# A change to a kernel

A Trainium2 kernel in raw Bass. Each change is traced through the code before it is run; then its result is given, and at the end why.

## The inputs

From the reference program:

~~~python
kernel_name = 'mk_seq_postln_d1_jaxref_r4_95c1f3'
~~~

The reference program's inputs, by name, type and shape:

~~~text
L0_attn_x: float32 [8, 1024, 256]
L0_attn_w_q: float32 [256, 256]
L0_attn_s_q: float32 []
L0_attn_b_q: float32 [256]
L0_attn_w_k: float32 [256, 256]
L0_attn_s_k: float32 []
L0_attn_b_k: float32 [256]
L0_attn_w_v: float32 [256, 256]
L0_attn_s_v: float32 []
L0_attn_b_v: float32 [256]
L0_attn_w_o: float32 [256, 256]
L0_attn_s_o: float32 []
L0_attn_b_o: float32 [256]
L0_ffn_w_gate: float32 [704, 256]
L0_ffn_w_up: float32 [704, 256]
L0_ffn_w_down: float32 [256, 704]
~~~

## The kernel

This version passes the check below. Parts that the changes do not touch are left out, as marked.

~~~python
import itertools
import math
from contextlib import ExitStack
from dataclasses import dataclass
from typing import Callable
import concourse.bass as bass
from concourse import mybir
F32 = mybir.dt.float32
F32R = mybir.dt.float32r
BF16 = mybir.dt.bfloat16
ALU = mybir.AluOpType
ACT = mybir.ActivationFunctionType
AX = mybir.AxisListType
P = 128
BANK = 512
NB, S, H = 8, 1024, 256
T = NB * S
NH, D = 16, 16
I = 704
BLK = 16
HC = H // P
GH = 4
NG = NH // GH
AV = 32
GP = GH // 2
HALF = P // 2
PARTS_Q = (0, 0, 1)
PARTS_K = (0, 1, 0)
SLOTS = len(PARTS_Q)
DV = D + 1
NTILES = T // P
KR = SLOTS * D
KM = KR + 2
SCORE_ORDER = (1, 3, 0, 2)
ALONE_ORDER = (1, 0, 3, 2)
RING = 3
PR = 3
PAIRS = 3
LOADS = 16 * 4 * SLOTS
NGR = NB * NG
READY = NGR - NG - 1
QH = S // BANK
SB = 16
MU = GH * (S // P)
AHEAD = 6
LEAD = 2 * AHEAD
BQ = 32
ARRIVED = 16 * 2 * (P // BQ)
FILL = 3
TILES_RUN = NTILES + 9
EPS = 1e-5
STEP = 2.0 ** 22
BEND = (STEP / 6.0) ** 0.5
FLAT = STEP * 4.0 / 3.0
NUDGE = 1.0 - 2.0 ** -22
PRODUCTS = ((0, 0), (0, 1), (1, 0))
PROJECTED = ((0, 0), (1, 0), (0, 1))
MIDS = ((0.25, 0.5), (0.75, 0.5), (1.25, 0.5), (1.75, 0.5), (2.5, 1.0), (3.5, 1.0), (5.0, 2.0))
@dataclass
class Programs:
    sync: Callable
    gpsimd: Callable
    tensor: Callable
    scalar: Callable
    vector: Callable
class At:
    def __init__(self, r, k, unroll):
        self.r, self.k, self.u = r, k, unroll
    def plus(self, d):
        return At(self.r, self.k + d, self.u)
    def lin(self, a, c=0):
        return a * self.k + c if self.r is None else self.r * (a * self.u) + (a * self.k + c)
    def slot(self, n):
        return self.k % n
    def turn(self, n, a, c=0):
        if self.r is None:
            return a * (self.k // n) + c
        return self.r * (a * (self.u // n)) + (a * (self.k // n) + c)
    def ok(self, n):
        return self.r is not None or 0 <= self.k < n
def steps(eng, first, lo, hi, last, unroll):
    assert (hi - lo) % unroll == 0
    for k in range(first, lo):
        yield At(None, k, unroll)
    with eng.Fori(0, (hi - lo) // unroll, 1) as r:
        for j in range(unroll):
            yield At(r, lo + j, unroll)
    for k in range(hi, last):
        yield At(None, k, unroll)
def wait(eng, sem, n):
    if isinstance(n, int):
        if n > 0:
            eng.wait_ge(sem, n)
    else:
        assert n.min_val > 0
        eng.wait_ge(sem, n)
class Chain:
    def __init__(self, eng, sem, per_step, i):
        self.eng, self.sem, self.n, self.per, self.i = eng, sem, 0, per_step, i
    def __call__(self, ins):
        self.n += 1
        ins.then_inc(self.sem, 1)
        self.eng.wait_ge(self.sem, self.i.lin(self.per, self.n))
    def close(self):
        assert self.n == self.per, (self.n, self.per)
def max_tile_at(u):
    return u % 2, (u // 2) % GP, u // GH
def max_column(u):
    half, pair, t = max_tile_at(u)
    return (half * GP + pair) * (S // P) + t
class MaximaOut:
    def __init__(self, turned_rows, mrow, turned, parted, arrived):
        self.turned_rows, self.mrow, self.turned, self.parted, self.arrived = turned_rows, mrow, turned, parted, arrived
    def turn(self, nc, dve, negmax, i):
        wait(dve, self.parted, i.lin(2))
        nc.vector.transpose(self.turned_rows[:, :], negmax[:, i.slot(RING)]).then_inc(self.turned, 1)
    def part(self, nc, pool, i):
        pool.wait_ge(self.turned, i.lin(1, 1))
        wait(pool, self.arrived, i.lin(ARRIVED))
        nc.gpsimd.tensor_copy(self.mrow[:, 0], self.turned_rows[:, :]).then_inc(self.parted, 1)
        pool.wait_ge(self.parted, i.lin(2, 1))
        nc.gpsimd.tensor_tensor(self.mrow[:, 1], self.turned_rows[:, :], self.mrow[:, 0].bitcast(F32),
                                ALU.subtract).then_inc(self.parted, 1)
    def into_stack(self, sp, qs, i):
        sp.wait_ge(self.parted, i.lin(2, 2))
        for part in range(2):
            rows = qs[KR + part:P:HALF, i.slot(RING)].bitcast(F32).rearrange("a j (t b q) -> a (j t) b q", b=P // BQ,
                                                                             q=BQ)
            for b in range(P // BQ):
                sp.dma_start(rows[:, :, b, :], self.mrow[b * BQ:(b + 1) * BQ, part].bitcast(F32)
                             ).then_inc(self.arrived, 16)
def build(nc, x, w_q, s_q, b_q, w_k, s_k, b_k, w_v, s_v, b_v, w_o, s_o, b_o, w_gate, w_up, w_down, out):
    x_tok = x.rearrange("b s h -> (b s) h")
    out_tok = out.rearrange("b s h -> (b s) h")
    qk_dram = nc.dram_tensor("qk_parts", [2, 2, NB, H, S], F32, kind="Internal").ap()
    ctx_dram = nc.dram_tensor("ctx_raw", [NG, P, T], F32, kind="Internal").ap()
    rden_dram = nc.dram_tensor("rden", [NH, T], F32, kind="Internal").ap()
    ready_dram = nc.dram_tensor("ready", [READY, P, 2 * HC * 2 * P], F32, kind="Internal").ap()
    with ExitStack() as ctx:
        sb = lambda name, shape, dt=F32: ctx.enter_context(nc.sbuf_tensor(name, shape, dt))
        sem = lambda name: ctx.enter_context(nc.semaphore(name))
        local = lambda inner: lambda name, shape, dt=F32: inner.enter_context(nc.sbuf_tensor(name, shape, dt))
        ps = ctx.enter_context(nc.psum_tensor("ps", [P, 8, BANK], F32))
# ... lines 144 to 158 left out
        sums = sb("sums", [GH * SB, QH, BANK // SB])
        maxima_out = MaximaOut(turned_rows, mrow, sem("mrow_turned"), sem("mrow_parted"), sem("mrow_in"))
        qk_stored = [sem(f"qk_stored{j}") for j in range(2)]
        craw_ready = sem("craw_ready")
# ... lines 163 to 172 left out
        v_ready = sem("v_ready")
# ... lines 174 to 204 left out
            def _(sp):
                first.sync(sp)
                second.sync(sp)
                third.sync(sp, range(TILES_RUN))
            @block.gpsimd
            def _(pool):
                first.gpsimd(pool)
                second.gpsimd(pool)
                third.gpsimd(pool, range(TILES_RUN))
            @block.tensor
            def _(pe):
                first.tensor(pe)
                second.tensor(pe)
                third.tensor(pe, range(FILL, TILES_RUN))
            @block.scalar
            def _(act):
                first.scalar(act)
                second.scalar(act)
                third.scalar(act, range(FILL, TILES_RUN))
            @block.vector
            def _(dve):
                first.vector(dve)
                second.vector(dve)
                third.vector(dve, range(FILL, TILES_RUN))
def project(nc, sb, sem, x_tok, ws, ss, bs, ffn_ws, amax_w, rcp_w, scales_done, qk_dram, vals, ps, ident, wT, s_all, b_col, b_row, numbers, weights_in,
            qk_consts_in, vo_consts_in, qs, ks, stack_in, negmax, maxima_out, qk_stored, qk_float, v_ready):
    C = BANK
    NCH = T // C
    TJ = C // P
    MAX_FROM = S // C + 3
    MAX_PER = 4
    TURN = MAX_FROM + MU // MAX_PER
    LAST = NTILES - S // P
    MX, QK, VV = 2, 4, 6
# ... lines 239 to 266 left out
    max_psum = sem("max_psum0")
    max_read = sem("max_read0")
    max_whole = sem("max_whole0")
    def w_bank(m):
        return (MX, MX + 1, VV, MX)[m]
    def units(i):
        first = (i.k - MAX_FROM) * MAX_PER
        if i.k < MAX_FROM:
            return [None] * MAX_PER
        return [u if u < MU + LEAD else None for u in range(first, first + MAX_PER)]
    def unit_at(u):
        group, n = divmod(u, MU)
        return group, n // (2 * GP), (n // 2) % GP, n % 2
    def scale_job(i):
        return {MAX_FROM + 1: 0, MAX_FROM + 3: 1, NCH - 4: 2}.get(i.k)
    def staged(job):
        if job == 2:
            return stage[:, 0:HC * I]
        return stage[0:I // 8, :]
    def chunks():
        return (At(None, k, 2) for k in range(NCH))
    def load_chunk(eng, i):
        eng.dma_start(xin[:, i.slot(2)], x_tok[bass.ds(i.lin(C), C), :].rearrange("(j p) h -> p j h", p=P)
                      ).then_inc(x_in[i.slot(2)], 16)
    def sync(sp):
        def load_weights(m):
            sp.dma_start(w_nat[:, m], ws[m].rearrange("(c p) i -> p c i", p=P)).then_inc(weights_in[m], 16)
# ... lines 294 to 299 left out
        def first_groups(i):
            for group, first in ((0, S // C), (1, TURN - 4)):
                if i.k == first:
                    for n in range(S // C):
                        sp.wait_ge(qk_stored[n], 64)
                    sp.wait_ge(ones_ready, 2)
                if first <= i.k < first + len(PARTS_Q):
                    for side, stack in enumerate((qs, ks)):
                        load_stack(sp, At(None, group, RING), side, i.k - first, qk_dram, stack, stack_in)
        def stage_weights(job):
            if job is None:
                return
            wait(sp, scales_done, 3 * job)
            src = (ffn_ws[2].rearrange("(c p) i -> p c i", p=P) if job == 2
                   else ffn_ws[job].rearrange("(j p) h -> p j h", p=I // 8))
            dst = staged(job).rearrange("p (c i) -> p c i", c=src.shape[1])
            sp.dma_start(dst, src).then_inc(stage_in, 16)
# ... lines 317 to 327 left out
    def gpsimd(pool):
# ... lines 329 to 339 left out
        pool.wait_ge(ident_ready, 1)
        nc.gpsimd.memset(vals[:, 0:LAST, :, D:DV], 1.0).then_inc(v_ones, 1)
        for n, value in enumerate((EPS, -0.5, 1e-12, FLAT)):
            nc.gpsimd.memset(numbers[:, n:n + 1], value).then_inc(numbers_ready, 1)
        pool.wait_ge(v_ones, 1)
        pool.wait_ge(numbers_ready, 4)
        for half in range(2):
            top = half * HALF
            nc.gpsimd.memset(ks[top + P // 4:top + HALF, :, :, :].bitcast(F32), 1.0).then_inc(ones_ready, 1)
        pool.wait_ge(ones_ready, 2)
        pool.wait_ge(wT_psum, 4)
        nc.gpsimd.memset(vals[:, LAST:, :, D:DV], 1.0).then_inc(v_ones, 1)
        maxima_out.part(nc, pool, At(None, 0, RING))
    def tensor(pe):
        def weights_by_input(m):
            pe.wait_ge(weights_in[m], 16)
            if m == 3:
                pe.wait_ge(w_split, 1)
            for c in range(HC):
                for o in range(HC):
                    last = nc.tensor.transpose(ps[:, w_bank(m), c * H + o * P:c * H + (o + 1) * P],
                                               w_nat[:, m, o, c * P:(c + 1) * P], ident[:, :])
            last.then_inc(wT_psum, 1)
        def transpose_x(i):
            pe.wait_ge(x_in[i.slot(2)], i.turn(2, 16, 16))
            wait(pe, xT_ready, i.lin(1))
            for c in range(HC):
                for j in range(TJ):
                    last = nc.tensor.transpose(ps[:, c, j * P:(j + 1) * P],
                                               xin[:, i.slot(2), j, c * P:(c + 1) * P], ident[:, :])
            last.then_inc(xT_psum, 1)
        def max_unit(i, k):
# ... lines 372 to 375 left out
            if u % MU == 0:
                pe.wait_ge(stack_in[group], LOADS)
            wait(pe, max_read, u)
            for half in range(2):
                rows = slice(half * HALF, half * HALF + KR)
                last = nc.tensor.matmul(ps[:, MX + half, :], qs[rows, group, pair, t * P:(t + 1) * P],
                                        ks[rows, group, pair, bank * BANK:(bank + 1) * BANK],
                                        start=True, stop=True)
            last.then_inc(max_psum, 1)
        def queries_and_keys(i, m):
            wait(pe, qk_float, i.lin(4, m - 1))
            for n, (a, b) in enumerate(PROJECTED):
                if m == 0:
                    pe.wait_ge(x_split if b else xh_ready, i.lin(1, 1))
                x_half = xl if b else xh
                for c in range(HC):
                    last = nc.tensor.matmul(ps[:, QK + m % 2, :], wqk[:, a, m // 2, c, (m % 2) * P:(m % 2 + 1) * P],
                                            x_half[:, i.slot(2), c, :], start=n == 0 and c == 0,
                                            stop=n == len(PROJECTED) - 1 and c == HC - 1)
            last.then_inc(qk_psum, 1)
        def values(i, j):
            if j % 2 == 0:
                wait(pe, v_ready, i.lin(2, j // 2 - 1))
            for c in range(HC):
                last = nc.tensor.matmul(ps[:, VV + j // 2, (j % 2) * H:(j % 2 + 1) * H],
                                        xT[:, i.slot(2), c, j * P:(j + 1) * P], wT[:, 0, c, :],
                                        start=c == 0, stop=c == HC - 1)
            if j % 2 == 1:
                last.then_inc(v_psum, 1)
# ... lines 405 to 441 left out
    def scalar(act):
        def copy_xT(i):
            act.wait_ge(xT_psum, i.lin(1, 1))
            if i.plus(2).ok(NCH):
                load_chunk(act, i.plus(2))
            wait(act, v_psum, i.lin(2, -2))
            nc.scalar.activation(xh[:, i.slot(2)], ps[:, 0:2, :], ACT.Copy).then_inc(xh_ready, 1)
            nc.scalar.activation(xT[:, i.slot(2)], ps[:, 0:2, :], ACT.Copy).then_inc(xT_ready, 1)
        def copy_weights(m):
            act.wait_ge(wT_psum, m + 1)
            dst = wqk[:, 0, m] if m < 2 else wT[:, m - 2]
            nc.scalar.activation(dst, ps[:, w_bank(m), :].rearrange("p (c o) -> p c o", c=HC),
                                 ACT.Copy).then_inc(wT_ready, 1)
        def copy_qk(i, m):
            act.wait_ge(qk_psum, i.lin(4, m + 1))
            wait(act, qk_split, i.lin(4, m - 1))
            nc.scalar.activation(qf[:, m % 2], ps[:, QK + m % 2, :], ACT.Identity,
                                 bias=b_col[:, m // 2, m % 2:m % 2 + 1],
                                 scale=s_all[:, m // 2:m // 2 + 1])
            nc.scalar.activation(parts[:, i.slot(2), m, 0], ps[:, QK + m % 2, :], ACT.Identity,
                                 bias=b_col[:, m // 2, m % 2:m % 2 + 1],
                                 scale=s_all[:, m // 2:m // 2 + 1]).then_inc(qk_float, 1)
        copy_weights(0)
        copy_xT(At(None, 0, 2))
        copy_weights(1)
        copy_weights(2)
        for i in chunks():
            if i.k == 1:
                copy_weights(3)
            if 0 < i.k < NCH - 1:
                copy_xT(i.plus(1))
            wait(act, qk_stored[i.slot(2)], i.turn(2, 64))
            if i.k == 0:
                act.wait_ge(qk_consts_in[0], 32)
            copy_qk(i, 0)
            copy_qk(i, 1)
            if i.k == 0:
                copy_xT(i.plus(1))
                act.wait_ge(qk_consts_in[1], 32)
            copy_qk(i, 2)
            copy_qk(i, 3)
    def vector(dve):
        def take_max(i, k):
            u = units(i)[k]
            if u is not None:
                group, t, pair, bank = unit_at(u)
                dve.wait_ge(max_psum, u + 1)
                both = halfmax[:, group, bank].rearrange("p (a n) -> p a n", a=2)
                nc.vector.tensor_reduce(both[:, :, pair * (S // P) + t:pair * (S // P) + t + 1], ps[:, MX:MX + 2, :],
                                        AX.X, ALU.max, negate=True).then_inc(max_read, 1)
        def whole_max(group, tiles, done):
            whole, first, second = (a.rearrange("p (h t) -> p h t", t=S // P)[:, :, 0:tiles]
                                    for a in (negmax[:, group], halfmax[:, group, 0], halfmax[:, group, 1]))
            dve.wait_ge(max_read, done)
            nc.vector.tensor_tensor(whole, first, second, ALU.min).then_inc(max_whole, 1)
        def split_x(i):
            dve.wait_ge(xT_ready, i.lin(1, 1))
            nc.vector.tensor_tensor(xl[:, i.slot(2)], xT[:, i.slot(2)], xh[:, i.slot(2)].bitcast(F32),
                                    ALU.subtract).then_inc(x_split, 1)
        def split_weights(m):
            dve.wait_ge(wT_ready, m + 1)
            nc.vector.tensor_tensor(wqk[:, 1, m], ps[:, w_bank(m), :].rearrange("p (c o) -> p c o", c=HC),
                                    wqk[:, 0, m].bitcast(F32), ALU.subtract).then_inc(w_split, 1)
        def split_qk(i, m):
            p = parts[:, i.slot(2), m]
            dve.wait_ge(qk_float, i.lin(4, m + 1))
            nc.vector.tensor_tensor(p[:, 1], qf[:, m % 2], p[:, 0].bitcast(F32),
                                    ALU.subtract).then_inc(qk_split, 1)
        def weight_scales(job):
# ... lines 511 to 521 left out
            nc.vector.reciprocal(rcp_w[0:np_, job, 0:nb], amax_w[0:np_, job, 0:nb]).then_inc(scales_done, 1)
        def values(i, n):
            dve.wait_ge(v_psum, i.lin(2, n + 1))
            for j in (2 * n, 2 * n + 1):
                last = nc.vector.scalar_tensor_tensor(
                    out=vals[:, i.k * TJ + j, :, 0:D],
                    in0=ps[:, VV + n, (j % 2) * H:(j % 2 + 1) * H].rearrange("p (h d) -> p h d", d=D),
                    scalar=s_all[:, 2:3], in1=b_row[:, 0].rearrange("p (h d) -> p h d", d=D),
                    op0=ALU.mult, op1=ALU.add)
            last.then_inc(v_ready, 1)
        split_weights(0)
        split_x(At(None, 0, 2))
        split_weights(1)
        for i in chunks():
# ... lines 536 to 548 left out
            if i.k == NTILES // TJ - S // C:
                dve.wait_ge(wT_psum, 4)
            values(i, 0)
            take_max(i, 2)
            split_qk(i, 2)
# ... lines 554 to 556 left out
            split_qk(i, 3)
            values(i, 1)
            weight_scales(scale_job(i.plus(-1)))
        whole_max(1, LEAD // GH, MU + LEAD)
    return Programs(sync, gpsimd, tensor, scalar, vector)
def ffn_weight_jobs(wgu, wd):
    np_ = wgu.shape[0]
    return [(wgu[:, 0].rearrange("p j (n e) -> p (j n) e", e=BLK), np_, 8 * H // BLK),
            (wgu[:, 1].rearrange("p j (n e) -> p (j n) e", e=BLK), np_, 8 * H // BLK),
            (wd[:, :, :].rearrange("p c (n e) -> p (c n) e", e=BLK), P, HC * I // BLK)]
def invert_sums(nc, dve, i, sums, craw_stored, rden_ready):
    for qh in range(QH):
        dve.wait_ge(craw_stored[qh], i.lin(32, 32))
    nc.vector.reciprocal(sums[:, :, :], sums[:, :, :]).then_inc(rden_ready, 1)
def store_rden(sp, i, rden_dram, sums, rden_ready, rden_stored):
    sp.wait_ge(rden_ready, i.lin(1, 1))
    n = i.lin(1)
    for qh in range(QH):
        dst = rden_dram[bass.ds((n % NG) * GH, GH), bass.ds((n // NG) * S + qh * BANK, BANK)]
        sp.dma_start(dst.rearrange("h (s n) -> h s n", s=SB), sums[:, qh]).then_inc(rden_stored, 16)
def load_raw(sp, p, x_tok, ctx_dram, rden_dram, dst, loaded):
    raw = ctx_dram.rearrange("(c g) (h a) t -> c (g h) a t", c=HC, a=AV)[:, :, 0:D, :]
    rden = rden_dram.rearrange("(c h) t -> c h t", c=HC)
    tokens = bass.ds(p * 2 * P, 2 * P)
    for c in range(HC):
        sp.dma_start(dst[:, 0, c], raw[c, :, :, tokens]).then_inc(loaded, 16)
        sp.dma_start(dst[:, 2, c], rden[c, :, tokens].unsqueeze(1).to_broadcast([NH // HC, D, 2 * P])
                     ).then_inc(loaded, 16)
    sp.dma_start(dst[:, 1], x_tok[tokens, :].rearrange("(j p) h -> p j h", p=P)).then_inc(loaded, 16)
def load_ready(sp, p, ready_dram, pairs, pair_in):
    sp.dma_start(pairs[:, p % PAIRS, 0:2], ready_dram[p].rearrange("p (a c n) -> p a c n", a=2, c=HC)
                 ).then_inc(pair_in[p % PAIRS], 16)
def pair_loads(p):
    return sum(16 if q < READY else 80 for q in range(p % PAIRS, p + 1, PAIRS))
def load_stack(eng, i, side, j, qk_dram, stack, stack_in):
    n = i.slot(RING)
    groups = qk_dram[side].rearrange("t b (g j a d) n -> t (b g) a d j n", d=D, a=2, j=GP)
    part = (PARTS_Q, PARTS_K)[side][j]
    for half in range(2):
        src = groups[part, bass.ds(i.lin(1), 1), half].rearrange("x d j n -> (x d) j n")
        at = half * HALF + j * D
        eng.dma_start(stack[at:at + D, n].bitcast(F32), src).then_inc(stack_in[n], 16)
def load_stacks(eng, i, qk_dram, qs, ks, stack_in):
    for side, stack in enumerate((qs, ks)):
        for j in range(len(PARTS_Q)):
            load_stack(eng, i, side, j, qk_dram, stack, stack_in)
def attend(nc, sb, sem, room, qk_dram, vals, ctx_dram, rden_dram, ps, ident, ffn_ws, amax_w, rcp_w,
           scales_done, ffn_w_in, wguT, wdT, qs, ks, stack_in, negmax, maxima_out, qk_stored, qk_float, v_ready, wt_ready, wt_split, craw, sums,
           craw_ready, craw_stored, rden_ready, rden_stored, x_tok, ready_dram, passing, pairs, pair_in, passing_stored, b_row, fq, wd,
           wt_psum, numbers, spare, fill):
    KT = S // P
    ST = QH * KT
    SRING = 3
    MX, SC, PV = 0, 4, 7
    WB = I // 8
    FQ_PER_GROUP = 8
    FQ_STEPS = 6 * (2 * len(MIDS) + 5)
    prob = room[:, :].rearrange("p (r h n) -> p r h n", r=PR, h=GH)
    wgu = sb("wgu", [WB, 2, 8, H])
    max_psum = sem("max_psum")
    max_read = sem("max_read")
    score_psum = sem("score_psum")
    prob_ready = sem("prob_ready")
    pv_done = sem("pv_done")
    fq_chain = sem("fq_chain")
    passing_in = sem("passing_in")
    passing_ready = sem("passing_ready")
    def projections_done(eng):
        for j in range(2):
            eng.wait_ge(qk_stored[j], 64 * (T // BANK // 2))
        eng.wait_ge(v_ready, 2 * (T // BANK))
    BARE = (NGR - 1) * ST - AHEAD
    BARE_BANKS = (0, 2, 3, 4)
    WT = 5
    PIECES = 2
    FILL_PE = {(NGR - 1) * ST + 2: (1, 0), (NGR - 1) * ST + 3: (1, 1),
               (NGR - 1) * ST + 6: (2, 0), (NGR - 1) * ST + 7: (2, 1)}
    FILL_ACT = {(NGR - 1) * ST + 6: (1, 1), (NGR - 1) * ST + 8: (2, 2), (NGR - 1) * ST + 11: (2, 1)}
    def number(i, s):
        return i.k * ST + s
    def paired(i, s):
        return number(i, s) > BARE
    def score_order(i, s):
        return ALONE_ORDER if paired(i, s) else SCORE_ORDER
    def score_bank(i, s, n):
        if paired(i, s):
            return BARE_BANKS[((number(i, s) - BARE - 1) * GH + n) % len(BARE_BANKS)]
        return SC + (number(i, s) * GH + n) % SRING
    def prob_slot(i, s):
        return (i.k * ST + s) % PR
    def scores_due(i, s, n):
        return s * GH + n - (len(BARE_BANKS) if paired(i, s) else SRING) + 1
    def items():
        for g in range(1, NGR):
            for u in range(LEAD if g == 1 else 0, MU):
                yield g, u
    item = {which: n for n, which in enumerate(items())}
    def groups():
        return (At(None, k, RING) for k in range(-1, NGR))
    def maxima(i, s):
        if s < ST - AHEAD:
            return i.plus(1), 2 * (s + AHEAD)
        return i.plus(2), 2 * (s - (ST - AHEAD))
    def sync(sp):
        projections_done(sp)
        def store(i, qh):
            sp.wait_ge(craw_ready, i.lin(QH, qh + 1))
            n = i.lin(1)
            sp.dma_start(ctx_dram[bass.ds(n % NG, 1), :, bass.ds((n // NG) * S + qh * BANK, BANK)]
                         .rearrange("a p n -> (a p) n"), craw[:, qh]).then_inc(craw_stored[qh], 16)
            if qh == 0:
                wait(sp, rden_stored, i.lin(16 * QH))
            sp.dma_start(sums[:, qh], craw[D:P:AV, qh, :].rearrange("h (s n) -> h s n", s=SB)
                         ).then_inc(craw_stored[qh], 16)
        def load_passing(p):
            done = (p // (NG) + 1) * NG
            for qh in range(QH):
                sp.wait_ge(craw_stored[qh], 32 * done)
            sp.wait_ge(rden_stored, 16 * QH * done)
            wait(sp, passing_stored, 16 * p)
            load_raw(sp, p, x_tok, ctx_dram, rden_dram, passing, passing_in)
        def store_passing(p):
            sp.wait_ge(passing_ready, 2 * (p + 1))
            sp.dma_start(ready_dram[p].rearrange("p (a c n) -> p a c n", a=2, c=HC), passing[:, 0:2]
                         ).then_inc(passing_stored, 16)
        for i in groups():
            if i.ok(NGR - 2):
                wait(sp, pv_done, i.lin(ST))
                load_stacks(sp, i.plus(2), qk_dram, qs, ks, stack_in)
            if i.k == 0:
                for j in range(2):
                    sp.dma_start(wgu[:, j], ffn_ws[j].rearrange("(j p) h -> p j h", p=WB)).then_inc(ffn_w_in[j], 16)
                sp.dma_start(wd[:, :, :], ffn_ws[2].rearrange("(c p) i -> p c i", p=P)).then_inc(ffn_w_in[2], 16)
            if i.plus(-1).ok(NGR):
                store_rden(sp, i.plus(-1), rden_dram, sums, rden_ready, rden_stored)
            if i.plus(-NG - 1).ok(READY):
                store_passing(i.k - NG - 1)
            if i.ok(NGR):
                store(i, 0)
            if i.plus(-NG).ok(READY):
                load_passing(i.k - NG)
            if i.ok(NGR - 1):
                maxima_out.into_stack(sp, qs, i.plus(1))
            if i.k == NGR - 3:
                sp.wait_ge(passing_stored, 16 * PAIRS)
                for p in range(PAIRS):
                    load_ready(sp, p, ready_dram, pairs, pair_in)
            if i.ok(NGR):
                store(i, 1)
    def tensor(pe):
        def max_due(i, u):
            if u == 0:
                pe.wait_ge(stack_in[i.slot(RING)], i.turn(RING, LOADS, LOADS))
            wait(pe, max_read, item[i.k, u] - 1)
        def max_bank(i, u, bank):
            half, pair, t = max_tile_at(u)
            rows = slice(half * HALF, half * HALF + KR)
            return nc.tensor.matmul(ps[:, MX + 2 * (item[i.k, u] % 2) + bank, :],
                                    qs[rows, i.slot(RING), pair, t * P:(t + 1) * P],
                                    ks[rows, i.slot(RING), pair, bank * BANK:(bank + 1) * BANK],
                                    start=True, stop=True)
        def score_tile(i, s, n):
            slot = i.slot(RING)
            if s == 0 and n == 0:
                pe.wait_ge(maxima_out.arrived, i.lin(ARRIVED, ARRIVED))
            wait(pe, prob_ready, i.lin(ST * GH, scores_due(i, s, n)))
            if number(i, s) == BARE + 1 and n == 0:
                pe.wait_ge(max_read, len(item))
            if i.k == 0 and s * GH + n < SRING:
                pe.wait_ge(qk_float, 4 * (T // BANK) - 1 + n % 2)
                pe.wait_ge(v_ready, 2 * (T // BANK) - 1)
            qh, kt = divmod(s, KT)
            pair, half = divmod(score_order(i, s)[n], 2)
            rows = slice(half * HALF, half * HALF + KM)
            nc.tensor.matmul(ps[:, score_bank(i, s, n), :],
                             ks[rows, slot, pair, kt * P:(kt + 1) * P],
                             qs[rows, slot, pair, qh * BANK:(qh + 1) * BANK],
                             start=True, stop=True).then_inc(score_psum, 1)
        def max_and_scores(j, u, ahead, first):
            if j is not None:
                max_due(j, u)
            for bank in range(QH):
                if j is not None:
                    last = max_bank(j, u, bank)
                    if bank == QH - 1:
                        last.then_inc(max_psum, 1)
                if ahead is not None:
                    score_tile(*ahead, first + bank)
        def values(i, s, half):
            qh, kt = divmod(s, KT)
            cols = slice(half * BANK // 2, (half + 1) * BANK // 2)
            if half == 0:
                pe.wait_ge(prob_ready, i.lin(ST * GH, (s + 1) * GH))
                if kt == 0:
                    wait(pe, craw_ready, i.lin(QH, qh))
                if i.k == 0 and s == 0:
                    pe.wait_ge(v_ready, 2 * (T // BANK))
            for h in range(GH):
                last = nc.tensor.matmul(ps[h * AV:h * AV + DV, PV, cols],
                                        vals[:, i.k // NG * KT + kt, i.k % NG * GH + h, :],
                                        prob[:, prob_slot(i, s), h, cols], start=kt == 0 and half == 0,
                                        stop=kt == KT - 1 and half == 1)
            if half == 1:
                last.then_inc(pv_done, 1)
        def weights_across(n):
            u, piece = divmod(n, PIECES)
            if not 0 <= u < 2 * HC:
                return
            m, c = divmod(u, HC)
            if n == 0:
                pe.wait_ge(fq_chain, FQ_STEPS)
            if piece == 0:
                wait(pe, wt_split, u)
            for j in range(4 * piece, 4 * piece + 4):
                last = nc.tensor.transpose(ps[:, WT + j // 4, (j % 4) * WB:(j % 4 + 1) * WB],
                                           wgu[:, m, j, c * P:(c + 1) * P], ident[0:WB, 0:WB])
            if piece == PIECES - 1:
                last.then_inc(wt_psum, 1)
        piece = [0]
        for i in groups():
            for s in range(ST - 1 if i.k < 0 else 0, ST):
                ahead = (i.plus(1), 0) if s == ST - 1 else (i, s + 1)
                ahead = ahead if ahead[0].ok(NGR) else None
                j, u = maxima(i, s)
                j = j if j.ok(NGR) and i.k >= 0 else None
                max_and_scores(j, u, ahead, 0)
                before = (i, s - 1) if s else (i.plus(-1), ST - 1)
                if number(i, s) >= BARE:
                    max_and_scores(None, None, ahead, 2)
                    for half in range(2):
                        values(*before, half)
                    if number(i, s) in FILL_PE:
                        k, c = FILL_PE[number(i, s)]
                        fill.tensor(pe, [k], [c])
                    else:
                        weights_across(piece[0])
                        piece[0] += 1
                    continue
                if before[0].ok(NGR):
                    values(*before, 0)
                max_and_scores(j, u + 1, ahead, 2)
                if before[0].ok(NGR):
                    values(*before, 1)
        for half in range(2):
            values(At(None, NGR - 1, RING), ST - 1, half)
    def scalar(act):
        def exps(i, s, tiles):
            wait(act, pv_done, i.lin(ST, s - (PR - 1)))
            for n in tiles:
                act.wait_ge(score_psum, i.lin(ST * GH, s * GH + n + 1))
                nc.scalar.activation(prob[:, prob_slot(i, s), score_order(i, s)[n], :],
                                     ps[:, score_bank(i, s, n), :],
                                     ACT.Exp, scale=float(D) ** -0.5).then_inc(prob_ready, 1)
        def copy_values(i, qh):
            act.wait_ge(pv_done, i.lin(ST, (qh + 1) * KT))
            wait(act, craw_stored[qh], i.lin(32))
            nc.scalar.activation(craw[:, qh], ps[:, PV, :], ACT.Copy).then_inc(craw_ready, 1)
        for i in groups():
            for s in range(ST):
                j, t = (i.plus(1), 0) if s == ST - 1 else (i, s + 1)
                before, qh = (i, s // KT - 1) if s else (i.plus(-1), QH - 1)
                if j.ok(NGR):
                    exps(j, t, range(0, GH - 1))
                if s % KT == 0 and before.ok(NGR):
                    copy_values(before, qh)
                if j.ok(NGR):
                    exps(j, t, range(GH - 1, GH))
                if number(i, s) == NGR * ST - 1:
                    nc.scalar.activation(spare[:, :], numbers[:, 0:1], ACT.Silu)
                if number(i, s) in FILL_ACT:
                    k, lag = FILL_ACT[number(i, s)]
                    fill.scalar(act, [k], [lag])
        copy_values(At(None, NGR - 1, RING), QH - 1)
    def vector(dve):
        def weights_across(u):
            m, c = divmod(u, HC)
            dve.wait_ge(wt_psum, u + 1)
            across = ps[:, WT:WT + 2, 0:4 * WB]
            high, low = (wguT[:, part, c, m * I:(m + 1) * I].rearrange("p (b n) -> p b n", b=2)
                         for part in range(2))
            nc.vector.tensor_copy(high, across).then_inc(wt_ready, 1)
            dve.wait_ge(wt_ready, u + 1)
            nc.vector.tensor_tensor(low, across, high.bitcast(F32), ALU.subtract).then_inc(wt_split, 1)
        for i in groups():
            if i.k < 0:
                continue
            for s in range(ST):
                if i.k == NGR - 1 and s == 4:
                    for u in range(2 * HC):
                        weights_across(u)
                if s == 4 and i.plus(-1).ok(NGR):
                    invert_sums(nc, dve, i.plus(-1), sums, craw_stored, rden_ready)
                j, first = maxima(i, s)
                for u in (first, first + 1):
                    if j.ok(NGR):
                        bank = MX + 2 * (item[j.k, u] % 2)
                        dve.wait_ge(max_psum, j.lin(MU, u + 1 - MU - LEAD))
                        nc.vector.tensor_reduce(negmax[:, j.slot(RING), max_column(u):max_column(u) + 1],
                                                ps[:, bank:bank + 2, :], AX.XY, ALU.max,
                                                negate=True).then_inc(max_read, 1)
                    if s == ST - AHEAD and u == 0 and i.ok(NGR - 1):
                        dve.wait_ge(max_read, item[i.k + 1, MU - 1] + 1)
                        maxima_out.turn(nc, dve, negmax, i.plus(1))
        fill.vector(dve, range(FILL))
    def gpsimd(pool):
        n = [0]
        group = [1]
        def link(ins):
            n[0] += 1
            ins.then_inc(fq_chain, 1)
            pool.wait_ge(fq_chain, n[0])
            if n[0] % FQ_PER_GROUP == 0:
                next_maxima()
        def pass_pair(p):
            pool.wait_ge(passing_in, 80 * (p + 1))
            nc.gpsimd.tensor_tensor(passing[:, 0], passing[:, 0], passing[:, 2],
                                    ALU.mult).then_inc(passing_ready, 1)
            for j in range(2):
                last = nc.gpsimd.tensor_tensor(passing[:, 1, j], passing[:, 1, j], b_row[:, 1], ALU.add)
            last.then_inc(passing_ready, 1)
        def next_maxima():
            maxima_out.part(nc, pool, At(None, group[0], RING))
            group[0] += 1
            if 0 <= group[0] - 2 - NG < READY:
                pass_pair(group[0] - 2 - NG)
        next_maxima()
        projections_done(pool)
# ... lines 884 to 886 left out
        for job, half in itertools.product(range(3), range(2)):
            w, np_, nb = ffn_weight_jobs(wgu, wd)[job]
            nb = nb // 2
            blocks = slice(half * nb, (half + 1) * nb)
            w = w[:, blocks]
            norm, mag, tmp = (f[0:np_, 0:nb * BLK].rearrange("p (n e) -> p n e", e=BLK) for f in fq)
# ... lines 893 to 909 left out
def feed_buffers(sb):
    IC = (I + P - 1) // P
    NBX, NBH = H // BLK, I // BLK
# ... lines 913 to 927 left out
def feed(nc, sem, room, first_room, buffers, x_tok, ctx_dram, rden_dram, out_tok, ps, ident, wT, s_all, b_row, wguT, wd, wdT,
         wt_psum, wt_ready, wt_split, numbers, sums, craw_ready, craw_stored, rden_ready, rden_stored,
         ready_dram, pairs, pair_in, passing_stored):
    NT = T // P
    IC = (I + P - 1) // P
    DN, WO, HT, GU = (0, 7), 1, 2, 4
    U = 7
    NBX, NBH = H // BLK, I // BLK
    RDEN_IN, RDEN_OUT = 6, 8
    RAW = 2 * READY
    def takes(room):
        taken = [0]
        def take(*shape):
            at = taken[0]
            taken[0] = at + math.prod(shape)
            part = room[:, at:taken[0]]
            return part if len(shape) == 1 else part.rearrange("p (a b) -> p a b", a=shape[0])
        return take
# ... lines 946 to 967 left out
    def due(eng, name, n):
        wait(eng, sems[name], min(n, NT) if isinstance(n, int) else n)
    def each(ks):
        return (At(None, k, U) for k in ks)
    def sync(sp, ks):
        def load(t):
# ... lines 974 to 981 left out
            else:
                if p == READY:
                    for qh in range(QH):
                        sp.wait_ge(craw_stored[qh], 32 * NGR)
                    sp.wait_ge(rden_stored, 16 * QH * NGR)
                load_raw(sp, p, x_tok, ctx_dram, rden_dram, pairs[:, p % PAIRS], pair_in[p % PAIRS])
        for i in each(ks):
# ... lines 989 to 1000 left out
    def part_of(t, c):
        return slice(0, P) if c < IC - 1 else slice(t.slot(2) * HALF, (t.slot(2) + 1) * HALF)
    def across(t, c):
        if c < IC - 1:
            return slice(0, P), slice(c * P, (c + 1) * P)
        return slice(0, part_of(t, c).stop), slice(I - part_of(t, c).stop, I)
    def tensor(pe, ks, cs=range(HC)):
        def output_projection(t):
            pair, half = t.k // 2, t.k % 2
# ... lines 1010 to 1033 left out
        def h_by_width(t):
            due(pe, "hq_ready", t.lin(1, 1))
            for c in (4, 5, 0, 1, 2, 3):
                rows, columns = across(t, c)
                last = nc.tensor.transpose(ps[rows, HT + c // 4, (c % 4) * P:(c % 4 + 1) * P],
                                           hq[:, columns], ident[:, :])
                if c in (3, IC - 1):
                    last.then_inc(sems["hT_psum"], 1)
        def wd_across(n):
            pe.wait_ge(wt_ready, 2 * HC + n)
            for c in (2 * n, 2 * n + 1):
                for tile in range(1 if c < IC - 1 else 2):
                    rows, columns = across(At(None, tile, U), c)
                    if tile == 1:
                        pe.wait_ge(craw_ready, QH * NGR)
                    for o in range(HC):
                        last = nc.tensor.transpose(
                            ps[rows, DN[tile], (c % 2) * H + o * P:(c % 2) * H + (o + 1) * P],
                            wd[:, o, columns], ident[:, :])
            last.then_inc(wt_psum, 1)
# ... lines 1054 to 1069 left out
        def x1_by_width(t):
            due(pe, "xq_ready", t.lin(1, 1))
            due(pe, "xqT_ready", t.lin(1))
            wait(pe, sems["hT_ready"], min(t.lin(2, 1 - 2 * 3), 2 * NT))
            for c in range(HC):
                last = nc.tensor.transpose(x_across[:, c * P:(c + 1) * P], xq[:, c * P:(c + 1) * P],
                                           ident[:, :])
            last.then_inc(sems["xt_psum"], 1)
# ... lines 1078 to 1085 left out
    def scalar(act, ks, lags=range(10)):
        def shift(t, n, at, chain):
            link = Chain(act, sems[chain], 2, t)
            link(nc.scalar.activation(centre[:, n, 0:1], mv[:, at, 0:1], ACT.Copy, scale=-1.0))
            link(nc.scalar.activation(centre[:, n, 1:2], centre[:, n, 0:1], ACT.Copy, scale=rstd[:, at, 1:2]))
            link.close()
        def output(t):
            due(act, "rstd2_ready", t.lin(1, 1))
            shift(t, 1, second(t), "shift2_chain")
            wait(act, stored[t.slot(2)], t.turn(2, 16))
            nc.scalar.activation(fin[:, t.slot(2)], z[:, t.slot(2)], ACT.Identity, bias=centre[:, 1, 1:2],
                                 scale=rstd[:, second(t), 1:2]).then_inc(sems["fin_ready"], 1)
        def x1_normal(t):
            due(act, "rstd1_ready", t.lin(1, 1))
            shift(t, 0, 0, "shift1_chain")
            due(act, "z_used", t.lin(1, 1 - U))
            nc.scalar.activation(x1[:, t.slot(U)], y[:, :], ACT.Identity, bias=centre[:, 0, 1:2],
                                 scale=rstd[:, 0, 1:2]).then_inc(sems["x1_ready"], 1)
        def silu(t):
            due(act, "gate_psum", t.lin(1, 1))
            due(act, "h_made", t.lin(1))
            gate = ps[:, GU:GU + 3, :].rearrange("p b n -> p (b n)")[:, 0:I]
            nc.scalar.activation(sg[:, :], gate, ACT.Silu).then_inc(sems["silu_ready"], 1)
        def copy_hT(t):
            act.wait_ge(sems["hT_psum"], t.lin(2, 1))
            due(act, "dn_read", t.lin(1))
            if t.slot(2) == 0:
                due(act, "dn_psum", t.lin(1))
            rows = part_of(t, IC - 1)
            nc.scalar.activation(hT[:, 4, :], ps[:, HT + 1, 0:P], ACT.Copy)
            nc.scalar.activation(hT[rows, 5, :], ps[rows, HT + 1, P:2 * P],
                                 ACT.Copy).then_inc(sems["hT_ready"], 1)
            act.wait_ge(sems["hT_psum"], t.lin(2, 2))
            nc.scalar.activation(hT[:, 0:4, :].rearrange("p c n -> p (c n)"), ps[:, HT, :],
                                 ACT.Copy).then_inc(sems["hT_ready"], 1)
        def bend_x(t):
            due(act, "xn_ready", t.lin(1, 1))
            nc.scalar.activation(bend_of_x[:, :], xn[:, :], ACT.Square,
                                 scale=BEND).then_inc(sems["xbend_ready"], 1)
            due(act, "xbend_ready", t.lin(1, 1))
            due(act, "xgrid_ready", t.lin(1))
            nc.scalar.activation(xm[:, :], bend_of_x[:, :], ACT.Identity,
                                 bias=numbers[:, 3:4]).then_inc(sems["xm_ready"], 1)
        def bend_h(t):
            n = t.slot(2)
            due(act, "hn_ready", t.lin(1, 1))
            nc.scalar.activation(bend_of_h[:, :], hn[:, n], ACT.Square,
                                 scale=BEND).then_inc(sems["hbend_ready"], 1)
            due(act, "hbend_ready", t.lin(1, 1))
            due(act, "hgrid_ready", t.lin(1, -1))
            nc.scalar.activation(hm[:, n], bend_of_h[:, :], ACT.Identity,
                                 bias=numbers[:, 3:4]).then_inc(sems["hm_ready"], 1)
        def copy_wd(n):
            act.wait_ge(wt_psum, 2 * HC + n + 1)
            whole = min(2, IC - 1 - 2 * n)
            last = nc.scalar.activation(wdT[:, 2 * n:2 * n + whole, :],
                                        ps[:, DN[0], 0:whole * H].rearrange("p (c o) -> p c o", o=H), ACT.Copy)
            for tile in range(0 if whole == 2 else 2):
                rows = part_of(At(None, tile, U), IC - 1)
                last = nc.scalar.activation(wdT[rows, IC - 1, :], ps[rows, DN[tile], H:2 * H], ACT.Copy)
            last.then_inc(wt_ready, 1)
        def copy_xqT(t):
            due(act, "xt_psum", t.lin(1, 1))
            due(act, "up_psum", t.lin(1))
            nc.scalar.activation(xqT[:, 0].rearrange("p c n -> p (c n)"), x_across,
                                 ACT.Copy).then_inc(sems["xqT_high"], 1)
# ... lines 1152 to 1160 left out
        def link(ins):
            grids[0] += 1
            ins.then_inc(sems["grid_chain"], 1)
        def scale(top, scales):
            dve.wait_ge(sems["grid_chain"], grids[0])
            link(nc.vector.scalar_tensor_tensor(out=scales, in0=top, scalar=1.0 / 6.0,
                                                in1=numbers[:, 2:3].to_broadcast([P, top.shape[1]]), op0=ALU.mult,
                                                op1=ALU.max))
        def invert(scales, inverse):
            dve.wait_ge(sems["grid_chain"], grids[0])
            link(nc.vector.reciprocal(inverse, scales))
        class Grid:
            def __init__(self, t, src, blocks, norm, magic):
                self.t, self.src, self.blocks, self.norm, self.magic = t, src, blocks, norm, magic
            def top(self):
                link(nc.vector.tensor_reduce(self.blocks[:, 0], by(self.src), AX.X, ALU.max,
                                             apply_absolute_value=True))
            def divide(self):
                dve.wait_ge(sems["grid_chain"], grids[0])
                n = self.blocks.shape[2]
                return nc.vector.scalar_tensor_tensor(
                    out=by(self.norm), in0=by(self.src), scalar=NUDGE,
                    in1=self.blocks[:, 2].unsqueeze(2).to_broadcast([P, n, BLK]), op0=ALU.mult,
                    op1=ALU.mult)
            def add(self, bent):
                due(dve, bent, self.t.lin(1, 1))
                return nc.vector.tensor_tensor(self.norm, self.norm, self.magic, ALU.add)
# ... lines 1188 to 1258 left out
    def gpsimd(pool, ks):
        def power(t, n, chain, name):
            link = Chain(pool, sems[chain], 1, t)
            link(nc.gpsimd.tensor_tensor(rstd[:, n, 0:1], mv[:, n, 1:2], numbers[:, 0:1], ALU.add))
            nc.gpsimd.tensor_tensor(rstd[:, n, 1:2], rstd[:, n, 0:1], numbers[:, 1:2],
                                    ALU.pow).then_inc(sems[name], 1)
            link.close()
        for i in each(ks):
# ... lines 1267 to 1287 left out
            if t.ok(NT):
# ... lines 1289 to 1291 left out
                due(pool, "hgrid_ready", t.lin(1, 1))
                wait(pool, sems["hT_psum"], t.lin(2))
                nc.gpsimd.tensor_tensor(hq[:, :].rearrange("p (n e) -> p n e", e=BLK),
                                        hg[:, :].rearrange("p (n e) -> p n e", e=BLK),
# ... lines 1296 to 1303 left out
_INS = ["x", "w_q", "s_q", "b_q", "w_k", "s_k", "b_k", "w_v", "s_v", "b_v", "w_o", "s_o", "b_o"]
def kernel(**inputs):
# ... lines 1306 to 1312 left out
    for name in names:
# ... lines 1314 to 1317 left out
        args.append(nc.dram_tensor(f"in_{name}_dram", a.shape, _mybir.dt.from_np(a.dtype), kind="ExternalInput").ap())
    args.append(nc.dram_tensor("out_0_dram", (NB, S, H), F32, kind="ExternalOutput").ap())
# ... lines 1320 to 1323 left out
~~~

## The check

Each version is built for the chip and then run in the instruction-level simulator with its race detector on. The run must end, and the outputs must be finite and agree with the reference within bounds. A version can fail by a data race, a semaphore race, a deadlock, NaN or inf, wrong values, a read of memory that it has not written, or a refusal by the build. The simulator fills memory that was never written with NaN and refuses most reads of bytes that still belong to an earlier tile.

## Change 1, to the kernel above

~~~diff
--- before.py
+++ after.py
@@ -31,7 +31,7 @@
 NTILES = T // P
 KR = SLOTS * D
 KM = KR + 2
-SCORE_ORDER = (1, 3, 0, 2)
+SCORE_ORDER = (0, 2, 1, 3)
 ALONE_ORDER = (1, 0, 3, 2)
 RING = 3
 PR = 3
@@ -732,16 +732,39 @@
                              ks[rows, slot, pair, kt * P:(kt + 1) * P],
                              qs[rows, slot, pair, qh * BANK:(qh + 1) * BANK],
                              start=True, stop=True).then_inc(score_psum, 1)
-        def max_and_scores(j, u, ahead, first):
+        def scores(ahead, first):
+            if ahead is not None:
+                for n in (first, first + 1):
+                    score_tile(*ahead, n)
+        def half_step(half, j, u, ahead, before):
+            for cols in range(2):
+                if ahead is not None:
+                    score_tile(*ahead, 2 * half + cols)
+                if before is not None:
+                    values_of_half(*before, 1 - half, cols)
             if j is not None:
                 max_due(j, u)
-            for bank in range(QH):
-                if j is not None:
+                for bank in range(QH):
                     last = max_bank(j, u, bank)
-                    if bank == QH - 1:
-                        last.then_inc(max_psum, 1)
-                if ahead is not None:
-                    score_tile(*ahead, first + bank)
+                last.then_inc(max_psum, 1)
+        def values_of_half(i, s, keys, cols):
+            qh, kt = divmod(s, KT)
+            opens, closes = keys == 1 and cols == 0, keys == 0 and cols == 1
+            if opens:
+                pe.wait_ge(prob_ready, i.lin(ST * GH, (s + 1) * GH))
+                if kt == 0:
+                    wait(pe, craw_ready, i.lin(QH, qh))
+                if i.k == 0 and s == 0:
+                    pe.wait_ge(v_ready, 2 * (T // BANK))
+            rows = slice(keys * HALF, (keys + 1) * HALF)
+            queries = slice(cols * BANK // 2, (cols + 1) * BANK // 2)
+            for h in range(GH):
+                last = nc.tensor.matmul(ps[h * AV:h * AV + DV, PV, queries],
+                                        vals[rows, i.k // NG * KT + kt, i.k % NG * GH + h, :],
+                                        prob[rows, prob_slot(i, s), h, queries], start=kt == 0 and opens,
+                                        stop=kt == KT - 1 and closes)
+            if closes:
+                last.then_inc(pv_done, 1)
         def values(i, s, half):
             qh, kt = divmod(s, KT)
             cols = slice(half * BANK // 2, (half + 1) * BANK // 2)
@@ -779,24 +802,22 @@
                 ahead = ahead if ahead[0].ok(NGR) else None
                 j, u = maxima(i, s)
                 j = j if j.ok(NGR) and i.k >= 0 else None
-                max_and_scores(j, u, ahead, 0)
                 before = (i, s - 1) if s else (i.plus(-1), ST - 1)
-                if number(i, s) >= BARE:
-                    max_and_scores(None, None, ahead, 2)
-                    for half in range(2):
-                        values(*before, half)
-                    if number(i, s) in FILL_PE:
-                        k, c = FILL_PE[number(i, s)]
-                        fill.tensor(pe, [k], [c])
-                    else:
-                        weights_across(piece[0])
-                        piece[0] += 1
+                before = before if before[0].ok(NGR) else None
+                if number(i, s) < BARE:
+                    half_step(0, j, u, ahead, before)
+                    half_step(1, j, u + 1, ahead, before)
                     continue
-                if before[0].ok(NGR):
-                    values(*before, 0)
-                max_and_scores(j, u + 1, ahead, 2)
-                if before[0].ok(NGR):
-                    values(*before, 1)
+                scores(ahead, 0)
+                scores(ahead, 2)
+                for half in range(2):
+                    values(*before, half)
+                if number(i, s) in FILL_PE:
+                    k, c = FILL_PE[number(i, s)]
+                    fill.tensor(pe, [k], [c])
+                else:
+                    weights_across(piece[0])
+                    piece[0] += 1
         for half in range(2):
             values(At(None, NGR - 1, RING), ST - 1, half)
     def scalar(act):
~~~

### Trace

1. The diff, hunk by hunk.
- `SCORE_ORDER` becomes (0, 2, 1, 3). It touches the heads' order in score matmuls and exps, so `qs`/`ks` rows, `prob` head slots and score banks 4 to 6.
- `max_and_scores` is replaced by `scores` and `half_step`. These touch score banks, max banks 0 to 3, `max_psum`, `max_read` and `prob_ready`.
- `values_of_half` is new. It splits the contraction over keys into rows 0–63 and 64–127, with bank `PV` = 7, `vals`, `prob`, `craw_ready`, `v_ready` and `pv_done`.
- The main loop is rearranged: `half_step` below `BARE`, and `scores` plus the old `values` from `BARE` on.

2. Does the new order keep producer and consumer in agreement? The tensor side takes `divmod(score_order(i, s)[n], 2)`, and the scalar side writes `prob[:, prob_slot(i, s), score_order(i, s)[n], :]` from `score_bank(i, s, n)`. Both index the same tuple by n. The values need all four heads and wait for `(s + 1) * GH`. The order is consistent, and the bank depends on n alone.

3. Row groups now used: entries 0 and 2 give half 0, rows 0–49; entries 1 and 3 give half 1, rows 64–113. In `half_step(0, ...)` scores sit on rows from 0 while values use `keys` = 1, rows 64–127. In `half_step(1, ...)` scores sit on rows from 64 while values use rows 0–63. The split therefore pairs opposite row tiles.

4. First trip: i.k = -1, s = 15, number = -1. `ahead` is (0, 0), j is None because i.k < 0, and `before` is None. Scores n = 0..3 are issued. n = 3 waits for `prob_ready` 1, the exp of n = 0, whose score is already issued. The waits on `qk_float` and `v_ready` for n = 0, 1, 2 are still in `score_tile`. This trip proceeds.

5. Trip i.k = 0, s = 1: `before` = (0, 0). The sequence is score (0,2) n=0, values keys 1 cols 0, score n=1, values keys 1 cols 1, a max unit, score n=2, values keys 0 cols 0, score n=3, values keys 0 cols 1, a max unit. The opening part waits for `prob_ready` 4 and `v_ready`. `kt` = 0 and the `craw_ready` target is 0, so that wait is skipped. All three old waits are carried into `opens`.

6. Can score n = 3 now block for ever? For step s+1 it needs the first exp of step s+1, which waits for `pv_done` of s - 1, meaning values of steps up to s - 2. Those closed in the preceding trip. At s = 9, values of step 8 open `kt` = 0 and wait for `craw_ready` of the first half. Scalar reaches that copy after exps of step 9 tiles 0–2, whose scores were issued in trip 8, and after `pv_done` 8, also from trip 8. No cycle appears.

7. Max units: they now follow the scores and values, with the same items in the same order, one increment each on `last`. `max_due` still asks for `max_read` of item - 1, so the bank pair of item - 2 has been read. The vector loop is unchanged and counts agree.

8. Do the accumulation flags survive? `start` is set at `kt == 0 and opens`, keys 1 cols 0. By the Trainium skill's PSUM page, it clears bits over the bank's written quadrants. Keys 1 cols 1 then finds clear bits and overwrites; both keys 0 parts add. Heads lie in separate quadrants 0, 32, 64, 96. `closes` is keys 0 cols 1, the last issued, and carries `pv_done`. Flags are sound if the writes land one after another.

9. Operands: `vals[rows, ...]` and `prob[rows, ...]` start both at 0 or both at 64, K is 64, M is 17, N is 256. Every byte was written under the old full-row reads as well: `vals` by the projection, the ones column by memset, `prob` by exp. No unwritten read arises.

10. Do the two key halves meet in bank 7? For head 0, keys 1 writes `ps[0:17, 7, ...]` from the row tile at 64; keys 0 writes the same partitions from the row tile at 0. Before the change each values matmul used all 128 rows, so no values matmuls from two distinct row tiles wrote bank 7. The Trainium skill's PSUM page states that different row tiles may not access one bank at the same time, that software must synchronise them, and that the collision in one bank × quadrant is an error or gives wrong sums.

11. Is there a wait between keys 1 cols 1 and keys 0 cols 0 at s = 1? The waits between are `max_due` (reads of older items), and score n = 2, whose `scores_due` is (s+1)*4 + 0, all exps of step s. None depends on the values just issued. Score n = 3 waits only on the exp of score 0, issued before them. `pv_done` is incremented only at the closing part, and the tensor queue does not wait for it. No semaphore orders the two row tiles.

12. Does queue order close it? In between lie two max matmuls on rows from 0 and score n = 2 on rows from 64. That score shares the row tile with keys 1, so it cannot stream before them, and keys 0 starts after it in program order. This separates them in time, probably well. The TensorE page says matmuls start and complete in program order, yet the same skill describes concurrent row tiles and asks for synchronisation. Spacing is not a semaphore.

13. The reverse switch: keys 0 cols 1 of one step, then max u+1 on rows from 64, score n = 0 on rows from 0, then keys 1 cols 0 of the next step. The opening wait is `prob_ready` of an already finished step. At `kt == 0` a `craw_ready` wait does order it; at the other seven tiles nothing does. The same exposure recurs.

14. Last trips: number `BARE` - 1 uses `half_step`; from `BARE` = (NGR-1)*16 - 6 on, `maxima` points at group NGR or NGR + 1, so j was None and dropping it loses no unit. Full-row `values` resume, using both row tiles at once. `FILL_PE` and `weights_across` are kept.

15. Weighing: semaphore counts, flags, operands and the transition hold. The one open place is bank 7, written from two row tiles with queue order alone between them, at every values step below `BARE - 1`. The forecast is a bank conflict reported as a race, with real doubt, since the interposed matmuls on each row tile keep the writes apart in time and a checker that trusts queue order would let the version through.

Verdict before the run: it fails with a data race (chance of passing: 48 in 100).

### Result

The version failed with a data race.

~~~text
PsumBankConflict: PSUM bank conflict (core 0): PE WRITE(ps) and the earlier PE WRITE(ps) both use PSUM bank 7, partitions 0-31, and nothing orders them: the earlier instruction is PE instruction #763 and engine PE is only synchronized with PE instructions through #754. PSUM collision: two Tensor Engine matmuls from different row tiles (stationary operands at SBUF partitions 64 and 0, tiling mode 64x32) write the same PSUM bank quadrant (partitions 0-16 and 0-16) without ordering. The PE array runs different row tiles of one tiling mode concurrently; on trn2 this is NRT error 1004 (PSUM_COLLISION) at 4 or more fp32 columns per matmul and silently wrong sums at 1-2 columns.
Prior Instruction I-4466 :  PE Matmult out=[dt.float32@ps_set+3840:[[4096, 17], [1, 256]]] in=[dt.float32@room_set+393472:[[6144, 64], [1, 256]], dt.float32@vals_set+1114112:[[17408, 64], [1, 17]]] start_tensor_calc=False stop_tensor_calc=False tile_size=(64, 32) tile_position=(64, 0) 
Current Instruction I-4475 :  PE Matmult out=[dt.float32@ps_set+3584:[[4096, 17], [1, 256]]] in=[dt.float32@room_set:[[6144, 64], [1, 256]], dt.float32@vals_set:[[17408, 64], [1, 17]]] start_tensor_calc=False stop_tensor_calc=False tile_size=(64, 32) tile_position=(0, 0) 
  Fil
~~~

## Trying a fix

Steps 10 and 11 found it: I-4466, offset 3840, is head 0's keys 1, cols 1; I-4475, offset 3584, keys 0, cols 0. PE instruction #763 lies beyond #754. Step 13's reverse switch needs a wait too; no bank is spare. The message ends cut at "Fil".

~~~diff
--- before.py
+++ after.py
@@ -619,4 +619,5 @@
     prob_ready = sem("prob_ready")
     pv_done = sem("pv_done")
+    pv_half = sem("pv_half")
     fq_chain = sem("fq_chain")
     passing_in = sem("passing_in")
@@ -751,5 +752,8 @@
             qh, kt = divmod(s, KT)
             opens, closes = keys == 1 and cols == 0, keys == 0 and cols == 1
+            if keys == 0 and cols == 0:
+                pe.wait_ge(pv_half, i.lin(ST, s + 1))
             if opens:
+                wait(pe, pv_done, i.lin(ST, s))
                 pe.wait_ge(prob_ready, i.lin(ST * GH, (s + 1) * GH))
                 if kt == 0:
@@ -764,4 +768,6 @@
                                         prob[rows, prob_slot(i, s), h, queries], start=kt == 0 and opens,
                                         stop=kt == KT - 1 and closes)
+            if keys == 1 and cols == 1:
+                last.then_inc(pv_half, 1)
             if closes:
                 last.then_inc(pv_done, 1)
@@ -769,4 +775,6 @@
             qh, kt = divmod(s, KT)
             cols = slice(half * BANK // 2, (half + 1) * BANK // 2)
+            if half == 0 and number(i, s) == BARE - 1:
+                pe.wait_ge(pv_done, i.lin(ST, s))
             if half == 0:
                 pe.wait_ge(prob_ready, i.lin(ST * GH, (s + 1) * GH))
~~~

`pv_half` reaches 16k + s + 1 at keys 1, cols 1, before keys 0 starts; `pv_done` at 16k + s closes the previous step before keys 1 starts, and covers the handover to full-row `values`. Each wait names increments already issued on the same queue, so it cannot deadlock, and later increments follow it. One semaphore is added. A second fault hidden behind bank 7 is the remaining risk, and a modest one. Chance of passing: 88 in 100.

The patched version passed the check.

The run confirms that the two waits in `values_of_half` order the row tiles both ways; the patched version was not run on a chip. The patch cures the fault. It keeps the interleaving with scores. The wait at `BARE - 1` goes beyond the message's rule, which speaks of row tiles of one tiling mode.

## Why change 1 failed

The rule on the Trainium skill's PSUM page is that different row tiles may not access one bank at the same time and software must synchronise them; the message applies it to writes to one quadrant of a bank from different row tiles of one tiling mode. Before the change each values matmul used all 128 rows, so its writes to bank 7 came from no second row tile. The skill measures the collision as error 1004 or wrong sums; whether these writes, with other matmuls between, overlap on a chip is not run.

The trace in hindsight. The forecast was right, at 48 in 100 for passing. Steps 10 and 11 decided it, and the pair of step 11 is the one reported. Step 12's "probably well" stayed a guess about timing. Step 2's clause that the bank depends on n alone is false: `score_bank` also takes the step through `number(i, s)`. Producer and consumer use the same function, so its conclusion holds. The result settles that the checker does not accept queue order across row tiles of one tiling mode that write one quadrant of a PSUM bank, although the TensorE page says matmuls start and complete in order; it does not settle the chip's timing. Step 13's reverse switch is, by the code, a second exposure that the message does not report; the patched version guards it with `wait(pe, pv_done, i.lin(ST, s))`, and no run had the forward wait without this one.

To carry over. When matmuls from different row tiles of one tiling mode write one quadrant of a PSUM bank, even at different columns as the reported pair does, look for a wait that rests on the earlier matmuls' completion at each switch of row tile, in both directions; queue order and matmuls in between do not count as one for the checker.
